# A change to a kernel

A Trainium2 kernel in raw Bass. Each change is traced through the code before it is run; then its result is given, and at the end why.

## The inputs

From the reference program:

~~~python
kernel_name = 'mk_conv_preact_d2_conv_nchw256_r4_df77d2'
~~~

The reference program's inputs, by name, type and shape:

~~~text
x: float32 [8, 64, 16, 16]
L0_conv_in_proj_w: float32 [324, 64]
L0_conv_conv_w: float32 [128, 4]
L0_conv_conv_b: float32 [128]
L0_conv_dt_bias: float32 [4]
L0_conv_A_log: float32 [4]
L0_conv_D: float32 [4]
L0_conv_norm_w: float32 [64]
L0_conv_out_proj_w: float32 [64, 128]
L0_conv_se_w1: float32 [16, 64]
L0_conv_se_b1: float32 [16]
L0_conv_se_w2: float32 [64, 16]
L0_conv_se_b2: float32 [64]
L1_conv_bn1_g: float32 [64]
L1_conv_bn1_b: float32 [64]
L1_conv_bn1_m: float32 [64]
L1_conv_bn1_v: float32 [64]
L1_conv_conv1_w: float32 [64, 64, 3, 3]
L1_conv_bn2_g: float32 [64]
L1_conv_bn2_b: float32 [64]
L1_conv_bn2_m: float32 [64]
L1_conv_bn2_v: float32 [64]
L1_conv_conv2_w: float32 [64, 64, 3, 3]
L1_conv_threshold: float32 [1]
~~~

## The kernel

This version passes the check below. Parts that the changes do not touch are left out, as marked.

~~~python
from contextlib import ExitStack
import numpy as np
import concourse.bass as bass
from concourse import mybir
ALU = mybir.AluOpType
ACT = mybir.ActivationFunctionType
AX = mybir.AxisListType
F32 = mybir.dt.float32
BF16 = mybir.dt.bfloat16
P = 128
BATCH, CH, SIDE = 8, 64, 16
TOK = SIDE * SIDE
HALF_B = BATCH // 2
COLS = HALF_B * TOK
BANK = 512
HEADS, HDIM, NST, TAPS = 4, 16, 32, 4
CHUNK = 64
TILES = BATCH * TOK // P
# ... lines 19 to 25 left out
EPS = 1e-5
MAGIC = 1.5 * 2.0 ** 23
LEVELS = 255.0
# ... lines 29 to 31 left out
V_CBX, V_CBB, V_CBC = 4, 9, 14
V_D, V_NW = 15, 16
V_G1, V_B1, V_M1, V_V1 = 17, 18, 19, 20
V_G2, V_B2, V_M2, V_V2 = 21, 22, 23, 24
V_SB1, V_SB2 = 25, 26
V_TH = 27
V_DTB, V_ALOG = 28, 32
V_PAIR = 36
V_N = 36 + P
K_ID, K_HALF, K_ROW, K_DELTA, K_SEL = 0, 128, 320, 384, 448
K_N = 480
L_1, L_2, L_3, L_N = 0, 64, 96, 128
A_XS, A_B, A_C, A_Z, A_DT = 0, 64, 96, 128, 192
A_TAP = 128
A_N = 208
B_Z0, B_X0, B_O1, B_O2, B_F1, B_F2 = 0, 64, 128, 192, 256, 288
B_N = 416
UP = TAPS - 1 + TOK
def build(nc, x, wa, cw, wb, vec, cst, c1n, c1t, c2t, out):
    with ExitStack() as ctx:
        def sb(name, shape, dt=F32):
            return ctx.enter_context(nc.sbuf_tensor(name, shape, dt))
        def sem(name):
            return ctx.enter_context(nc.semaphore(name))
        x_sb = sb("x_sb", [P, HALF_B, TOK])
        wa_sb = sb("wa_sb", [P, A_N])
        wb_sb = sb("wb_sb", [P, B_N])
        vc = sb("vc", [P, V_N])
        cs = sb("cs", [P, K_N])
        w1n = sb("w1n", [P, W33])
        w1t = sb("w1t", [P, W33])
        w2t = sb("w2t", [P, W33])
        ident = cs[:, K_ID:K_ID + P]
        pair = vc[:, V_PAIR:V_PAIR + P]
        half_ones = cs[:, K_HALF:K_HALF + P]
# ... lines 67 to 70 left out
        st = sb("st", [P, HALF_B, 6])
        mv = sb("mv", [P, HALF_B, 2])
        msq = sb("msq", [P, HALF_B])
# ... lines 74 to 94 left out
        onesq = sb("onesq", [P, P])
        upto = sb("upto", [P, P])
        after = sb("after", [P, P])
# ... lines 98 to 110 left out
        zbf = sb("zbf", [P, BANK], BF16)
        sz = sb("sz", [P, COLS])
        sg0 = sb("sg0", [P, COLS])
        g0 = sb("g0", [P, COLS])
        lxb = sb("lxb", [P, COLS])
        dtw = sb("dtw", [P, IH, HDIM])
        yd = sb("yd", [P, COLS])
        ydx = sb("ydx", [P, COLS])
# ... lines 119 to 134 stand in the diff
        res = sb("res", [P, HALF_B, TOK])
        onep = sb("onep", [P, HALF_B])
        a4 = sb("a4", [P, HALF_B])
        b4 = sb("b4", [P, HALF_B])
        qa = sb("qa", [P, HALF_B, TOK])
        qb = sb("qb", [P, HALF_B, TOK])
        qc = sb("qc", [P, HALF_B, TOK])
        x0_sb = qc[:, :, :].rearrange("p b t -> p (b t)")
        h1 = sb("h1", [P, HALF_B, PSIDE, PSIDE], BF16)
        h2 = sb("h2", [P, HALF_B, PSIDE, PSIDE], BF16)
        o_sb = sb("o_sb", [P, HALF_B, TOK])
        preload = sb("preload", [P, 1])
        wk1 = sb("wk1", [P, 9, CH], BF16)
        wk2 = sb("wk2", [P, 9, CH], BF16)
        wsum = sb("wsum", [P, 4])
        wjunk = sb("wjunk", [P, W33])
        wmv = sb("wmv", [P, 2, 2])
        aw = sb("aw", [P, 2])
        mxs = sb("mxs", [1, CH])
        mxr = sb("mxr", [1, 1])
        sc = sb("sc", [P, 64])
        bnp = sb("bnp", [P, 8])
# ... lines 157 to 172 stand in the diff
        ones_ready, cw_ready, tap_ready, zero_u = (sem(n) for n in ("ones_ready", "cw_ready", "tap_ready", "zero_u"))
        xs_proj, b_proj, c_proj, dt_proj, z_proj, z0_proj, x0_proj = (
            sem(n) for n in ("xs_proj", "b_proj", "c_proj", "dt_proj", "z_proj", "z0_proj", "x0_proj"))
        x_silu, b_silu, c_silu = (sem(n) for n in ("x_silu", "b_silu", "c_silu"))
        a_ready, dt_arg, dt_neg, dt_exp, dt_ready, da_ready, parts_ready = (
            sem(n) for n in ("a_ready", "dt_arg", "dt_neg", "dt_exp", "dt_ready", "da_ready", "parts_ready"))
        row_ready, rows_sb, sums_ready, lx_ready, dl_ready = (
            sem(n) for n in ("row_ready", "rows_sb", "sums_ready", "lx_ready", "dl_ready"))
        spread, scanned = sem("spread"), sem("scanned")
        silu_z, z0_silu, gate_sb, gated0 = sem("silu_z"), sem("z0_silu"), sem("gate_sb"), sem("gated0")
        g_half, g_ready, g_sb, m_ready = (sem(n) for n in ("g_half", "g_ready", "g_sb", "m_ready"))
        dt_wide, prefix_sums, lxb_ready, yd_zero, yd_ready, ydx_ready = (
            sem(n) for n in ("dt_wide", "prefix_sums", "lxb_ready", "yd_zero", "yd_ready", "ydx_ready"))
# ... lines 186 to 194 stand in the diff
            sem(n) for n in ("relu1", "h1_ready", "conv1", "relu2", "h2_ready", "conv2", "o_done"))
        a4_ready, aw_ready, mxr_ready, norm_ready, hard_ready, w_mm, w_copy, w_pool, w_act = (sem(n) for n in ("a4_ready", "aw_ready", "mxr_ready", "norm_ready", "hard_ready", "w_mm", "w_copy", "w_pool", "w_act"))
        std_ready, w_norm, w_int, wq_ready, bn_ready, norm_w_ready, abs_sum, act_sum, w_stats, bn1_ready = (
            sem(n) for n in ("std_ready", "w_norm", "w_int", "wq_ready", "bn_ready", "norm_w_ready", "abs_sum", "act_sum", "w_stats", "bn1_ready"))
        block = ctx.enter_context(nc.Block())
        tiles = [(j, b, k) for j in range(2) for b in range(2) for k in range(2)]
        def tile(j, b, k, h=0):
            return 8 * j + 4 * b + 2 * k + h
        def wide(ap, n):
            return ap.unsqueeze(2).broadcast_to([ap.shape[0], ap.shape[1], n])
        @block.sync
        def _(sp):
            sp.dma_start(x_sb[:, 0:2, :], x[:, 0:2, :]).then_inc(ld_x0, 16)
            sp.dma_start(vc[:, :], vec).then_inc(ld_vec, 16)
            sp.dma_start(wa_sb[:, :], wa).then_inc(ld_wa, 16)
            sp.dma_start(w2t[:, :], c2t).then_inc(ld_w2t, 16)
            sp.dma_start(w1t[:, :], c1t).then_inc(ld_w1t, 16)
# ... lines 212 to 218 left out
        def _(pe):
            mul = nc.tensor.matmul
            def pair_stats(bank, col, turn):
                o = ps[:, bank, col:col + 2 * HALF_B].rearrange("p (b e) -> p b e", e=2)
                pe.wait_ge(mv_ready, turn)
                mul(o, pair, mv[:, :, :], start=True, stop=False)
                pe.wait_ge(msq_ready, turn)
                mul(o[:, :, 1], pair, msq[:, :], start=False, stop=True).then_inc(gm_ready, 1)
            def keep_warm(count, bank=WARM):
                for _ in range(count):
                    mul(ps[:, bank, :], zbf[:, 0:P], zbf[:, :], start=True, stop=True)
# ... lines 230 to 238 left out
            for j in range(2):
                for b in range(2):
# ... lines 241 to 244 left out
                    for k in range(2):
                        col = HEADS * tile(j, b, k)
                        at = TAPS - 1 + P * k
# ... lines 248 to 251 left out
            def half(p):
                return slice(CH * p, CH * p + CH)
            pe.wait_ge(zero_u, 1)
            pe.wait_ge(tap_ready, 1)
            def state_projection(at, bank_col):
                for k in range(TAPS):
                    for h, j, p in halves:
                        for b in range(2):
                            q = 32 * (2 * p + b)
                            last = mul(ps[q:q + 32, BC[j], bank_col:bank_col + TOK], wtap[half(h), k, at:at + 32],
                                       u[half(h), 2 * j + b, k:k + TOK], start=(k == 0), stop=(k == TAPS - 1),
                                       tile_position=(CH * h, q))
# ... lines 264 to 289 left out
            for j in range(2):
                for t in range(4):
                    at = HEADS * (8 * j + 2 * t)
# ... lines 293 to 328 left out
            def gate(bank, at, done):
                for h, j, p in halves:
                    last = mul(ps[half(p), bank[j], :], at[half(h), :], u[half(h), 2 * j:2 * j + 2, TAPS - 1:UP], start=True, stop=True,
                               tile_position=(CH * h, CH * p))
# ... lines 333 to 363 left out
                inner_products(0, b)
            for b in range(2):
                pe.wait_ge(g_half, b + 1)
                inner_products(1, b)
            pe.wait_ge(w_pool, 1)
            pe.wait_ge(w_stats, 2)
# ... lines 370 to 375 stand in the diff
                for q in range(4):
                    p, b = divmod(q, 2)
                    o = ps[32 * q:32 * q + 32, HB, :].rearrange("p (c j e) -> p c j e", j=2, e=CH)[:, :, j, :]
                    for c in (1, 2):
                        mul(o[:, c], bt[:, 2 * j, q, :], x2b[:, c - 1, 2 * j + b, p, :], start=(j == 0 and c == 1), stop=False)
            for j in range(2):
                for q in range(4):
                    p, b = divmod(q, 2)
                    o = ps[32 * q:32 * q + 32, HB, :].rearrange("p (c j e) -> p c j e", j=2, e=CH)[:, :, j, :]
# ... lines 385 to 389 left out
            def inside(j, b):
                for c2 in range(2):
                    s = half(c2)
                    for k in range(2):
                        for e in range(2):
                            for p in range(2):
                                for pr in range(2):
                                    q0 = 64 * p + 32 * pr
                                    i, head = tile(j, b, k, p), 2 * pr + e
                                    col = CHUNK * (2 * b + k)
                                    last = mul(ps[q0:q0 + 32, YA[j][c2], col:col + CHUNK], xdz[s, i, head, :, :], mm[s, i, head, :],
                                               start=(b, k, e) == (0, 0, 0), stop=(b, k, e) == (1, 1, 1), tile_position=(64 * c2, q0))
                return last
            pe.wait_ge(h_ready, 1)
            pe.wait_ge(scanned, 8)
            for j in range(2):
                for p in range(2):
                    for b in range(2):
                        q = 2 * p + b
                        s = slice(32 * q, 32 * q + 32)
                        for c in range(1, 4):
                            col = CHUNK * (4 * j + c)
# ... lines 412 to 487 stand in the diff
                    for far in range(2):
                        b = turn + 2 * far
                        for row in (0, CH):
                            col = CH - row if far else row
                            last = mul(ps[col:col + CH, CONV[turn] + far, 0:TOK], wk[row:row + CH, tap, :],
                                       src[row:row + CH, b, dy:dy + SIDE, dx:dx + SIDE], start=(tap == 0), stop=(tap == 8),
                                       tile_position=(row, col))
                return last
            pe.wait_ge(wq_ready, 1)
            for turn in range(2):
                pe.wait_ge(h1_ready, turn + 1)
                conv(turn, wk1, h1).then_inc(conv1, 1)
            pe.wait_ge(wq_ready, 2)
            for turn in range(2):
                pe.wait_ge(h2_ready, turn + 1)
                conv(turn, wk2, h2).then_inc(conv2, 1)
        @block.scalar
        def _(act):
            go = nc.scalar.activation
# ... lines 507 to 521 left out
            def spread_of(c, w):
# ... lines 523 to 526 left out
                go(wjunk[:, :], w[:, :], ACT.Square, scale=1.0 / W33 ** 0.5, bias=wsum[:, 2 + c:3 + c],
                   accum_out=wmv[:, c, 1:2]).then_inc(w_stats, 1)
# ... lines 529 to 553 left out
            for j in range(2):
                go(xc[:, 2 * j:2 * j + 2, :], ps[:, XS[j], :].rearrange("p (b t) -> p b t", b=2), ACT.Silu,
                   bias=vc[:, V_CBX:V_CBX + 1]).then_inc(x_silu, 1)
            act.wait_ge(w_mm, 2)
            go(sc[:, 1:2], ps[:, STAT, 80:81], ACT.Copy).then_inc(w_copy, 1)
            act.wait_ge(z0_proj, 1)
            for j in range(2):
                go(sg0[:, BANK * j:BANK * j + BANK], ps[:, ZB[j], :], ACT.Silu).then_inc(z0_silu, 1)
            act.wait_ge(bt_ready, 1)
            go(bt[:, :, :, :].rearrange("p c q n -> p (c q n)"), ps[:, BTB, :], ACT.Copy).then_inc(bt_sb, 1)
            act.wait_ge(x0_proj, 1)
            for j in range(2):
                go(x0_sb[:, BANK * j:BANK * j + BANK], ps[:, ZB[j], :], ACT.Copy).then_inc(gate_sb, 1)
            g_by_b = gsb[:, :, :].rearrange("p (j b i) t -> p b j (i t)", j=2, b=2)
            for b in range(2):
                act.wait_ge(g_ready, b + 1)
                go(g_by_b[:, b], ps[:, GB[b], :].rearrange("p (j c) -> p j c", j=2), ACT.Copy).then_inc(g_sb, 1)
            act.wait_ge(w_mm, 3)
            go(sc[:, 12:15], ps[:, STAT, 96:99], ACT.Copy).then_inc(w_copy, 1)
            act.wait_ge(z_proj, 1)
            for j in range(2):
# ... lines 575 to 607 stand in the diff
                go(qc[:, bs, :], ps[:, CONV[turn]:CONV[turn] + 2, 0:TOK], ACT.Relu,
                   scale=bnp[:, 2:3], bias=bnp[:, 3:4]).then_inc(relu2, 1)
        @block.vector
        def _(dve):
            n = [0]
            def seal(ins):
                n[0] += 1
                ins.then_inc(dve_step, 1)
                dve.wait_ge(dve_step, n[0])
            vec_ = nc.vector
            ts, tt, stt = vec_.tensor_scalar, vec_.tensor_tensor, vec_.scalar_tensor_tensor
            def channel_stats(turn):
                for b in range(HALF_B):
                    last = vec_.bn_aggr(mv[:, b, :], st[:, b, :])
                last.then_inc(mv_ready, 1)
                dve.wait_ge(mv_ready, turn)
                tt(msq[:, :], mv[:, :, 0], mv[:, :, 0], ALU.mult).then_inc(msq_ready, 1)
            def group_stats(bank, col, turn):
                g = ps[:, bank, col:col + 2 * HALF_B].rearrange("p (b e) -> p b e", e=2)
                dve.wait_ge(gm_ready, turn)
                seal(vec_.tensor_copy(gmean[:, :], g[:, :, 0]))
                seal(stt(gvar[:, :], gmean[:, :], -1.0, gmean[:, :], ALU.mult, ALU.mult))
                stt(gvar[:, :], g[:, :, 1], EPS, gvar[:, :], ALU.add, ALU.add).then_inc(var_ready, 1)
# ... lines 631 to 637 stand in the diff
                dve.wait_ge(ld, 16)
                for b in (2 * m, 2 * m + 1):
                    last = vec_.bn_stats(st[:, b, :], x_sb[:, b, :])
            seal(last)
            channel_stats(1)
            group_stats(STAT, 0, 1)
# ... lines 644 to 646 left out
            for b in (0, 2):
                ts(u[:, b, TAPS - 1:UP], x_sb[:, b, :], rstd[:, b:b + 1], nbias[:, b:b + 1], ALU.mult, ALU.add).then_inc(u_dve, 1)
            dve.wait_ge(ld_wa, 16)
            dve.wait_ge(cw_ready, 1)
            tt(wtap[:, :, :], ps[:, CWB, :].rearrange("p (k c) -> p k c", k=TAPS),
               wa_sb[:, 0:A_TAP].unsqueeze(1).broadcast_to([P, TAPS, A_TAP]), ALU.mult).then_inc(tap_ready, 1)
            dve.wait_ge(ld_w1n, 16)
            vec_.tensor_reduce(aw[:, 1:2], w1n[:, :], AX.X, ALU.max, apply_absolute_value=True).then_inc(aw_ready, 1)
# ... lines 655 to 676 left out
            def parts(step):
                for c2 in range(2):
# ... lines 679 to 681 left out
                    if step == 0:
                        ins = vec_.tensor_copy(damp[s, :, c2, 0, :], d)
                    elif step == 1:
                        ins = tt(r3, d, damp[s, :, c2, 0, :], ALU.subtract)
                    elif step == 2:
                        ins = vec_.tensor_copy(damp[s, :, c2, 1, :], r3)
                    else:
                        ins = tt(damp[s, :, c2, 2, :], r3, damp[s, :, c2, 1, :], ALU.subtract).then_inc(parts_ready, 1)
# ... lines 690 to 735 left out
            def blocks(j, b):
                i4 = slice(8 * j + 4 * b, 8 * j + 4 * b + 4)
                g = gsb[:, i4, :].unsqueeze(2).broadcast_to([P, 4, HEADS, CHUNK])
                tt(mm[:, i4, :, :], ell[:, j, :, b, :, :], g, ALU.mult).then_inc(m_ready, 1)
            def decayed(j):
                at = slice(BANK * j, BANK * j + BANK)
                later = lambda ap: ap.rearrange("p (b t) -> p b t", b=2)[:, :, CHUNK:TOK]
                dve.wait_ge(yi_ready, 2)
                tt(later(yd[:, at]), ps[:, YI[0]:YI[0] + 2, TOK * j + CHUNK:TOK * j + TOK], later(lxb[:, at]), ALU.mult).then_inc(yd_ready, 1)
                dve.wait_ge(yd_ready, j + 1)
                stt(ydx[:, at], xc[:, 2 * j:2 * j + 2, :].rearrange("p b t -> p (b t)"), vc[:, V_D:V_D + 1], yd[:, at],
                    ALU.mult, ALU.add).then_inc(ydx_ready, 1)
            def gated_y(j):
                at = slice(BANK * j, BANK * j + BANK)
                dve.wait_ge(ya_ready, j + 1)
                dve.wait_ge(ydx_ready, j + 1)
                by_chunk = "p (m c t) -> p m c t"
                a0 = YA[j][0]
                seal(tt(y1[:, at].rearrange(by_chunk, c=2, t=CHUNK),
# ... lines 755 to 787 stand in the diff
            decayed(0)
            dve.wait_ge(silu_z, 2)
# ... lines 790 to 823 stand in the diff
            dve.wait_ge(nbias_ready, 2)
# ... lines 825 to 830 stand in the diff
                return ts(qb[:, bs, :], qa[:, bs, :], 0.0, LEVELS, ALU.max, ALU.min)
# ... lines 832 to 843 stand in the diff
            seal(last)
            for turn, bs in enumerate(ROUNDS):
                dve.wait_ge(relu2, turn + 1)
                seal(ts(qb[:, bs, :], qc[:, bs, :], LEVELS, MAGIC, ALU.min, ALU.add))
# ... lines 848 to 858 stand in the diff
            n = [0]
            def seal(ins):
                n[0] += 1
                ins.then_inc(pool_step, 1)
                pool.wait_ge(pool_step, n[0])
            gp = nc.gpsimd
            gp.memset(onesq[:, :], 1.0).then_inc(ones_ready, 1)
            pool.wait_ge(ones_ready, 1)
            seal(gp.memset(mhalf[:, :], -0.5))
            seal(gp.memset(dam[:, :], 0.0))
            gp.memset(damp[:, :, :, :, :], 0.0).then_inc(zero_dam, 1)
            pool.wait_ge(zero_dam, 1)
            gp.memset(xdz[:, :, :, :, :], 0.0).then_inc(zero_xdz, 1)
# ... lines 872 to 878 stand in the diff
            pool.wait_ge(var_ready, 1)
            gp.tensor_tensor(rstd[:, :], gvar[:, :], mhalf[:, :], ALU.pow).then_inc(rstd_ready, 1)
            pool.wait_ge(rstd_ready, 1)
            pool.wait_ge(ld_cst, 16)
            gp.affine_select(upto[:, :], half_ones, [[1, P]], ALU.is_ge, 0.0, base=0, channel_multiplier=-1)
            gp.affine_select(after[:, :], half_ones, [[-1, P]], ALU.is_gt, 0.0, base=0, channel_multiplier=1)
            gp.affine_select(after2[:, :], onesq[:, :], [[-1, P]], ALU.is_gt, 0.0, base=0, channel_multiplier=1).then_inc(masks_ready, 1)
            pool.wait_ge(masks_ready, 1)
            gp.tensor_scalar(rsel[:, :], cs[:, K_ROW:K_ROW + CHUNK], 1.0, 0.0, ALU.mult, ALU.add).then_inc(sel_ready, 1)
            pool.wait_ge(sel_ready, 1)
            gp.tensor_scalar(sel[:, :, :].rearrange("p e (c s) -> p (e c) s", c=2), wide(cs[0:SELK, K_SEL:K_SEL + 2 * GRP], CHUNK),
                             1.0, 0.0, ALU.mult, ALU.add).then_inc(sel_ready, 1)
            pool.wait_ge(sel_ready, 2)
            gp.tensor_scalar(delta[:, :].rearrange("p (e t) -> p e t", t=CHUNK),
                             cs[:, K_DELTA:K_DELTA + CHUNK].unsqueeze(1).broadcast_to([P, 8, CHUNK]),
                             1.0, 0.0, ALU.mult, ALU.add).then_inc(delta_ready, 1)
            pool.wait_ge(delta_ready, 1)
            pool.wait_ge(dt_ready, 1)
            gp.tensor_scalar(dtw[:, :, :], wide(dtp[:, :], HDIM), 1.0, 0.0, ALU.mult, ALU.add).then_inc(dt_wide, 1)
# ... lines 898 to 908 stand in the diff
            pool.wait_ge(w_copy, 2)
            pool.wait_ge(w_stats, 2)
            seal(gp.tensor_tensor(sc[:, 1:2], sc[:, 1:2], sc[:, 34:35], ALU.pow))
            seal(gp.tensor_tensor(sc[:, 2:3], sc[:, 0:1], sc[:, 1:2], ALU.mult))
            gp.tensor_tensor(sc[:, 24:25], vc[:, V_TH:V_TH + 1], sc[:, 2:3], ALU.subtract).then_inc(norm_ready, 1)
            pool.wait_ge(hard_ready, 1)
            gp.tensor_scalar(sc[:, 9:11], wmv[:, :, 0], sc[:, 8:9], None, ALU.mult).then_inc(w_pool, 1)
            pool.wait_ge(w_pool, 1)
            seal(gp.tensor_scalar(bnp[:, 4:5], vc[:, V_V1:V_V1 + 1], EPS, None, ALU.add))
# ... lines 918 to 935 left out
            gp.tensor_scalar(sc[:, 16:18], sc[:, 6:8], sc[:, 8:9], None, ALU.mult).then_inc(w_pool, 1)
            pool.wait_ge(w_pool, 2)
            pool.wait_ge(gate_sb, 2)
            for m in range(2):
                at = slice(BANK * m, BANK * m + BANK)
                gp.tensor_tensor(g0[:, at], sg0[:, at], x0_sb[:, at], ALU.mult).then_inc(gated0, 1)
                pool.wait_ge(gated0, m + 1)
            pool.wait_ge(w_copy, 4)
            seal(gp.tensor_scalar(sc[:, 36:37], sc[:, 12:13], float(W33), -1.0, ALU.mult, ALU.add))
            seal(gp.tensor_tensor(sc[:, 36:37], sc[:, 36:37], sc[:, 34:35], ALU.pow))
            seal(gp.tensor_scalar(sc[:, 38:40], sc[:, 18:20], sc[:, 36:37], None, ALU.mult))
            seal(gp.tensor_tensor(sc[:, 38:40], sc[:, 38:40], sc[:, 32:34], ALU.pow))
# ... lines 948 to 960 stand in the diff
            pool.wait_ge(var_ready, 2)
            gp.tensor_tensor(rstd[:, :], gvar[:, :], mhalf[:, :], ALU.pow).then_inc(rstd_ready, 1)
def constants():
    c = np.zeros((P, K_N), np.float32)
    r = np.arange(P)
    c[:, K_ID:K_ID + P] = np.eye(P)
    c[:, K_HALF:K_HALF + P] = r[:, None] // 64 == r[None] // 64
    c[:, K_HALF + P:K_HALF + P + CH] = r[:, None] < 64
# ... lines 969 to 980 left out
def kernel(x, L0_conv_in_proj_w, L0_conv_conv_w, L0_conv_conv_b, L0_conv_dt_bias, L0_conv_A_log, L0_conv_D, L0_conv_norm_w,
# ... lines 982 to 991 left out
    for h in range(2):
# ... lines 993 to 997 left out
        for j in range(2):
            at = A_DT + 8 * j + 4 * (h ^ j)
# ... lines 1000 to 1015 left out
    vec[0:32, V_SB1] = np.tile(np.asarray(L0_conv_se_b1), 2)
# ... lines 1017 to 1036 left out
~~~

## The check

Each version is built for the chip and then run in the instruction-level simulator with its race detector on. The run must end, and the outputs must be finite and agree with the reference within bounds. A version can fail by a data race, a semaphore race, a deadlock, NaN or inf, wrong values, a read of memory that it has not written, or a refusal by the build. The simulator fills memory that was never written with NaN and refuses most reads of bytes that still belong to an earlier tile.

## Change 1, to the kernel above

~~~diff
--- before.py
+++ after.py
@@ -119,16 +119,21 @@
         y1 = sb("y1", [P, COLS])
         yg = sb("yg", [P, COLS])
         ysq = sb("ysq", [P, COLS])
-        ms = sb("ms", [P, TILES])
-        sd = sb("sd", [P, TILES])
         r0 = sb("r0", [P, TILES])
         rt = sb("rt", [P, TILES])
         rr = sb("rr", [P, TILES])
-        on = sb("on", [P, TILES, CH])
-        wo2 = sb("wo2", [P, 2, P])
+        yn = sb("yn", [P, COLS])
+        wo2 = sb("wo2", [P, CH])
+        epsc = sb("epsc", [1, 8])
+        ysum = sb("ysum", [P, HALF_B])
+        osq = sb("osq", [P, HALF_B])
+        oxs = sb("oxs", [P, HALF_B])
+        mom = sb("mom", [P, HALF_B, 2])
+        mt = sb("mt", [P, HALF_B])
+        junk_a = sb("junk_a", [P, TOK])
+        junk_v = sb("junk_v", [P, TOK])
         g0s = sb("g0s", [P, HALF_B])
         s4 = sb("s4", [P, HALF_B])
-        ones = sb("ones", [P, 1])
         f1 = sb("f1", [32, HALF_B])
         sg = sb("sg", [P, HALF_B])
         x1 = sb("x1", [P, HALF_B, TOK])
@@ -157,16 +162,16 @@
         ps = ctx.enter_context(nc.psum_tensor("ps", [P, 8, BANK], F32))
         XS, BC, DTB, STAT, WARM, CWB = (0, 1), (2, 3), 4, 7, 6, 0
         LXB, SPREAD, GB, ZB, XTB, BTB = (5, 6), (5, 6), (2, 3), (2, 3), (0, 1), 4
-        HB, YI, YA, OUT_T, SSQ, PO = 4, (5, 6), ((0, 1), (2, 3)), (5, 6), (0, 2), (4, 7)
-        SE, CONV = (0, 1), (2, 5)
+        HB, YI, YA, SSQ, RB, PO = 4, (5, 6), ((0, 1), (2, 3)), (0, 2), ((5, 6), (1, 3)), (4, 7)
+        SE, OSUM, CONV = (0, 1), (0, 6), (2, 5)
         ROUNDS = (slice(0, 4, 2), slice(1, 4, 2))
         ld_x0, ld_x1, ld_wa, ld_cw, ld_vec, ld_cst, ld_wb = (
             sem(n) for n in ("ld_x0", "ld_x1", "ld_wa", "ld_cw", "ld_vec", "ld_cst", "ld_wb"))
         ld_w1n, ld_w1t, ld_w2t = (sem(n) for n in ("ld_w1n", "ld_w1t", "ld_w2t"))
         st_out = sem("st_out")
         dve_step, pool_step = sem("dve_step"), sem("pool_step")
-        zero_bf, zero_dam, zero_xdz, zero_conv, masks_ready = (
-            sem(n) for n in ("zero_bf", "zero_dam", "zero_xdz", "zero_conv", "masks_ready"))
+        zero_bf, zero_dam, zero_xdz, zero_conv, zero_eps, masks_ready = (
+            sem(n) for n in ("zero_bf", "zero_dam", "zero_xdz", "zero_conv", "zero_eps", "masks_ready"))
         sel_ready, delta_ready = sem("sel_ready"), sem("delta_ready")
         mv_ready, msq_ready, gm_ready, var_ready, rstd_ready, nbias_ready, u_dve, u_act = (
             sem(n) for n in ("mv_ready", "msq_ready", "gm_ready", "var_ready", "rstd_ready", "nbias_ready", "u_dve", "u_act"))
@@ -186,9 +191,10 @@
         xt_ready, bt_ready, bt_sb, xd_ready, x2_ready = (
             sem(n) for n in ("xt_ready", "bt_ready", "bt_sb", "xd_ready", "x2_ready"))
         s_ready, h_ready, yi_ready, ya_ready = (sem(n) for n in ("s_ready", "h_ready", "yi_ready", "ya_ready"))
-        yg_ready, ysq_ready, out_t, ssq_ready, ms_ready, sd_ready, on_ready, o_ready = (
-            sem(n) for n in ("yg_ready", "ysq_ready", "out_t", "ssq_ready", "ms_ready", "sd_ready", "on_ready", "o_ready"))
-        rr_ready, g0_sum, osum_ready = sem("rr_ready"), sem("g0_sum"), sem("osum_ready")
+        yg_ready, ysq_ready, ssq_ready, r0_ready, rr_ready, rr_wide, yn_ready, o_ready = (
+            sem(n) for n in ("yg_ready", "ysq_ready", "ssq_ready", "r0_ready", "rr_ready", "rr_wide", "yn_ready", "o_ready"))
+        g0_sum, osum_ready, osq_ready, oxs_ready, mom_ready = (
+            sem(n) for n in ("g0_sum", "osum_ready", "osq_ready", "oxs_ready", "mom_ready"))
         s4_ready, f1_ready, f1_sb, f2_ready, sg_ready, x1_ready = (
             sem(n) for n in ("s4_ready", "f1_ready", "f1_sb", "f2_ready", "sg_ready", "x1_ready"))
         relu1, h1_ready, conv1, relu2, h2_ready, conv2, o_done = (
@@ -370,6 +376,8 @@
             mul(ps[:, STAT, 96:99], half_ones, sc[:, 8:11], start=True, stop=True).then_inc(w_mm, 1)
             pe.wait_ge(g_sb, 2)
             gate(ZB, wa_sb[:, A_Z:A_Z + CH], z_proj)
+            pe.wait_ge(scanned, 8)
+            keep_warm(6, SPREAD[1])
             pe.wait_ge(bt_sb, 1)
             pe.wait_ge(x2_ready, 6)
             for j in range(2):
@@ -412,76 +420,86 @@
                             last = mul(ps[half(p), YI[b], col:col + CHUNK], hc[s, c - 1, j, :],
                                        csilu[s, j, CHUNK * c:CHUNK * c + CHUNK], start=True, stop=True, tile_position=(32 * q, 64 * p))
                 last.then_inc(yi_ready, 1)
-            pe.wait_ge(xd_ready, 4)
-            pe.wait_ge(m_ready, 1)
-            inside(0, 0)
-            pe.wait_ge(m_ready, 2)
-            inside(0, 1).then_inc(ya_ready, 1)
-            pe.wait_ge(w_pool, 2)
-            mul(ps[:, STAT, 112:114], half_ones, sc[:, 16:18], start=True, stop=True).then_inc(w_mm, 1)
-            pe.wait_ge(silu_z, 2)
-            pe.wait_ge(m_ready, 3)
-            inside(1, 0)
             def gated_share(j):
                 for p in range(2):
                     h = p ^ j
                     mul(ps[half(h), PO[j], :], wb_sb[half(p), B_O1:B_O1 + CH], g0[half(p), BANK * j:BANK * j + BANK],
                         start=True, stop=False, tile_position=(CH * p, CH * h))
             def squares(j):
+                pe.wait_ge(yg_ready, j + 1)
+                mul(ps[:, SSQ[j], 0:8], onesq[0:1, :], epsc[:, :], start=True, stop=False)
                 pe.wait_ge(ysq_ready, j + 1)
                 for t in range(4):
                     at = slice(BANK * j + P * t, BANK * j + P * t + P)
-                    last = mul(ps[:, SSQ[j], 2 * t:2 * t + 2], ysq[:, at], cs[:, K_HALF + CH * j:K_HALF + CH * j + P:CH], start=True, stop=True)
+                    last = mul(ps[:, SSQ[j], 2 * t:2 * t + 2], ysq[:, at], cs[:, K_HALF + CH * j:K_HALF + CH * j + P:CH], start=False, stop=(t == 3))
                 last.then_inc(ssq_ready, 1)
-            def project(j):
-                for t in range(4):
-                    at = slice(BANK * j + P * t, BANK * j + P * t + P)
-                    last = mul(ps[:, OUT_T[j], P * t:P * t + P], yg[:, at], wo2[:, j, :], start=True, stop=True)
-                last.then_inc(out_t, 1)
-            squares(0)
+            def widen(j, b):
+                for k in range(2):
+                    for p in range(2):
+                        i = tile(j, b, k, p ^ j)
+                        last = mul(ps[half(p), RB[j][b], P * k:P * k + P], rr[:, i:i + 1].broadcast_to([P, CH]), ident, start=True, stop=True)
+                last.then_inc(rr_wide, 1)
+            def project(j, b):
+                pe.wait_ge(yn_ready, 2 * j + b + 1)
+                for p in range(2):
+                    h = p ^ j
+                    at = BANK * j + TOK * b
+                    last = mul(ps[half(h), PO[j], TOK * b:TOK * b + TOK], wo2[half(p), :], yn[half(p), at:at + TOK],
+                               start=False, stop=(b == 1), tile_position=(CH * p, CH * h))
+                last.then_inc(o_ready, 1)
+            def out_sums(j):
+                for p in range(2):
+                    h = p ^ j
+                    mul(ps[half(h), OSUM[j], 16:18], wb_sb[half(p), B_O1:B_O1 + CH], g0s[half(p), 2 * j:2 * j + 2],
+                        start=True, stop=False, tile_position=(CH * p, CH * h))
+                    last = mul(ps[half(h), OSUM[j], 16:18], wo2[half(p), :], ysum[half(p), 2 * j:2 * j + 2],
+                               start=False, stop=True, tile_position=(CH * p, CH * h))
+                last.then_inc(osum_ready, 1)
+            pe.wait_ge(xd_ready, 4)
+            pe.wait_ge(m_ready, 1)
+            inside(0, 0)
+            pe.wait_ge(m_ready, 2)
+            inside(0, 1).then_inc(ya_ready, 1)
+            pe.wait_ge(gated0, 2)
+            gated_share(0)
+            pe.wait_ge(m_ready, 3)
+            inside(1, 0)
+            pe.wait_ge(w_pool, 2)
+            mul(ps[:, STAT, 112:114], half_ones, sc[:, 16:18], start=True, stop=True).then_inc(w_mm, 1)
             pe.wait_ge(m_ready, 4)
             inside(1, 1).then_inc(ya_ready, 1)
-            pe.wait_ge(norm_w_ready, 1)
-            pe.wait_ge(yd_ready, 2)
-            project(0)
-            pe.wait_ge(gated0, 2)
-            gated_share(0)
-            squares(1)
-            project(1)
+            pe.wait_ge(zero_eps, 1)
+            squares(0)
             pe.wait_ge(w_copy, 4)
             gated_share(1)
-            def out_sums(j):
-                pe.wait_ge(on_ready, j + 1)
-                for p in range(2):
-                    h = p ^ j
-                    mul(ps[half(h), SE[j], 16:18], wb_sb[half(p), B_O1:B_O1 + CH], g0s[half(p), 2 * j:2 * j + 2], start=True, stop=False,
-                        tile_position=(CH * p, CH * h))
-                for b in range(2):
-                    for k in range(2):
-                        i = tile(j, b, k)
-                        last = mul(ps[:, SE[j], 16 + b:17 + b], on[:, i:i + 2, :].rearrange("p h e -> p (h e)"), ones[:, :],
-                                   start=False, stop=(b, k) == (1, 1))
-                last.then_inc(osum_ready, 1)
-            def back(j, *ts):
-                for t in ts:
-                    i = 8 * j + 2 * t
-                    last = mul(ps[:, PO[j], P * t:P * t + P], on[:, i:i + 2, :].rearrange("p h e -> p (h e)"), ident,
-                               start=False, stop=(t == 3))
-                return last
-            pe.wait_ge(yg_ready, 2)
+            keep_warm(2, YA[0][1])
+            squares(1)
+            pe.wait_ge(rr_ready, 1)
+            widen(0, 0)
+            widen(0, 1)
+            pe.wait_ge(norm_w_ready, 1)
+            project(0, 0)
+            pe.wait_ge(rr_ready, 2)
+            widen(1, 0)
+            widen(1, 1)
+            project(0, 1)
+            project(1, 0)
             pe.wait_ge(g0_sum, 2)
+            pe.wait_ge(yn_ready, 4)
             out_sums(0)
             out_sums(1)
-            back(0, 0, 1)
+            project(1, 1)
             pe.wait_ge(s4_ready, 1)
-            mul(ps[0:32, SE[0], 0:4], wb_sb[:, B_F1:B_F1 + 32], s4[:, :], start=True, stop=True).then_inc(f1_ready, 1)
-            back(0, 2, 3).then_inc(o_ready, 1)
+            mul(ps[0:32, SE[1], 0:4], wb_sb[:, B_F1:B_F1 + 32], s4[:, :], start=True, stop=True).then_inc(f1_ready, 1)
+            sums2 = ps[:, SE[0], 24:24 + 2 * HALF_B].rearrange("p (b e) -> p b e", e=2)
+            mul(sums2, pair, mv[:, :, :], start=True, stop=False)
+            mul(sums2[:, :, 1], pair, msq[:, :], start=False, stop=False)
             pe.wait_ge(f1_sb, 1)
-            mul(ps[:, SE[1], 0:4], wb_sb[0:32, B_F2:B_F2 + P], f1[:, :], start=True, stop=True).then_inc(f2_ready, 1)
-            back(1, 0, 1, 2, 3).then_inc(o_ready, 1)
-            keep_warm(11)
-            pair_stats(SE[0], 8, 2)
-            keep_warm(15)
+            mul(ps[:, SE[1], 4:8], wb_sb[0:32, B_F2:B_F2 + P], f1[:, :], start=True, stop=True).then_inc(f2_ready, 1)
+            keep_warm(4, CONV[0])
+            pe.wait_ge(mom_ready, 4)
+            mul(sums2, pair, mom[:, :, :], start=False, stop=True).then_inc(gm_ready, 1)
+            keep_warm(16, CONV[0])
             def conv(turn, wk, src):
                 for tap in range(9):
                     dy, dx = divmod(tap, 3)
@@ -575,33 +593,42 @@
                 go(sz[:, BANK * j:BANK * j + BANK], ps[:, ZB[j], :], ACT.Silu).then_inc(silu_z, 1)
             act.wait_ge(s_ready, 1)
             go(hc[:, :, :, :].rearrange("p c j e -> p (c j e)"), ps[:, HB, 0:6 * CH], ACT.Copy).then_inc(h_ready, 1)
+            go(preload[:, :], vc[:, V_V1:V_V1 + 1], ACT.Abs_reciprocal_sqrt)
             act.wait_ge(w_mm, 4)
             go(sc[:, 18:20], ps[:, STAT, 112:114], ACT.Copy).then_inc(w_copy, 1)
-            go(preload[:, :], vc[:, V_V1:V_V1 + 1], ACT.Sqrt)
-            def signed_weights(c, w, wk):
-                act.wait_ge(w_int, c + 1)
-                go(wk[:, :, :].rearrange("p a c -> p (a c)"), w[:, :], ACT.Copy, scale=2.0, bias=-LEVELS).then_inc(wq_ready, 1)
-            for j in range(2):
+            def squared(j):
                 act.wait_ge(yg_ready, j + 1)
                 go(ysq[:, BANK * j:BANK * j + BANK], yg[:, BANK * j:BANK * j + BANK], ACT.Square).then_inc(ysq_ready, 1)
-                act.wait_ge(ms_ready, j + 1)
-                go(sd[:, 8 * j:8 * j + 8], ms[:, 8 * j:8 * j + 8], ACT.Sqrt).then_inc(sd_ready, 1)
+            def first_root(j):
+                act.wait_ge(ssq_ready, j + 1)
+                go(r0[:, 8 * j:8 * j + 8], ps[:, SSQ[j], 0:8], ACT.Abs_reciprocal_sqrt, scale=1.0 / CH).then_inc(r0_ready, 1)
+            def out_square(b):
+                act.wait_ge(o_ready, 2 * (b // 2) + 2)
+                go(junk_a[:, :], ps[:, PO[b // 2], TOK * (b % 2):TOK * (b % 2) + TOK], ACT.Square,
+                   accum_out=osq[:, b:b + 1]).then_inc(osq_ready, 1)
+                act.wait_ge(osq_ready, b + 1)
+            squared(0)
+            first_root(0)
+            squared(1)
+            first_root(1)
             go(preload[:, :], vc[:, V_V1:V_V1 + 1], ACT.Sigmoid)
             act.wait_ge(w_pool, 1)
             go(sc[:, 26:27], sc[:, 24:25], ACT.Sigmoid, scale=-1.0).then_inc(w_act, 1)
+            out_square(0)
+            out_square(1)
+            out_square(2)
+            act.wait_ge(f1_ready, 1)
+            go(f1[:, :], ps[0:32, SE[1], 0:4], ACT.Relu, scale=1.0 / TOK, bias=vc[0:32, V_SB1:V_SB1 + 1]).then_inc(f1_sb, 1)
+            out_square(3)
+            act.wait_ge(f2_ready, 1)
+            go(sg[:, :], ps[:, SE[1], 4:8], ACT.Sigmoid, bias=vc[:, V_SB2:V_SB2 + 1]).then_inc(sg_ready, 1)
             act.wait_ge(std_ready, 1)
             for c, (w, ld) in enumerate(((w1t, ld_w1t), (w2t, ld_w2t))):
                 act.wait_ge(ld, 16)
-                go(w[:, :], w[:, :], ACT.Identity, scale=sc[:, 40 + c:41 + c], bias=sc[:, 44 + c:45 + c]).then_inc(w_norm, 1)
-            act.wait_ge(f1_ready, 1)
-            go(f1[:, :], ps[0:32, SE[0], 0:4], ACT.Relu, scale=1.0 / TOK, bias=vc[0:32, V_SB1:V_SB1 + 1]).then_inc(f1_sb, 1)
-            act.wait_ge(f2_ready, 1)
-            go(sg[:, :], ps[:, SE[1], 0:4], ACT.Sigmoid, bias=vc[:, V_SB2:V_SB2 + 1]).then_inc(sg_ready, 1)
-            signed_weights(0, w1t, wk1)
+                go(w[:, :], w[:, :], ACT.Relu, scale=sc[:, 40 + c:41 + c], bias=sc[:, 44 + c:45 + c]).then_inc(w_norm, 1)
             act.wait_ge(a4_ready, 2)
             for b in (2, 3):
                 go(qa[:, b, :], x1[:, b, :], ACT.Relu, scale=a4[:, b:b + 1], bias=b4[:, b:b + 1]).then_inc(relu1, 1)
-            signed_weights(1, w2t, wk2)
             act.wait_ge(bn_ready, 1)
             for turn, bs in enumerate(ROUNDS):
                 act.wait_ge(conv1, turn + 1)
@@ -631,7 +658,6 @@
             def negative_bias(turn):
                 dve.wait_ge(rstd_ready, turn)
                 stt(nbias[:, :], gmean[:, :], -1.0, rstd[:, :], ALU.mult, ALU.mult).then_inc(nbias_ready, 1)
-            vec_.memset(ones[:, :], 1.0)
             vec_.memset(u[:, :, 0:TAPS - 1], 0.0).then_inc(zero_u, 1)
             vec_.memset(zbf[:, :], 0.0).then_inc(zero_bf, 1)
             for m, ld in enumerate((ld_x0, ld_x1)):
@@ -755,33 +781,36 @@
                         ps[:, a0:a0 + 2, 0:4 * CHUNK].rearrange("p c (m t) -> p m c t", t=CHUNK),
                         ydx[:, at].rearrange(by_chunk, c=2, t=CHUNK), ALU.add))
                 tt(yg[:, at], y1[:, at], sz[:, at], ALU.mult).then_inc(yg_ready, 1)
-            def integer_weights(c, w):
+            def integer_weights(c, w, wk):
                 dve.wait_ge(w_norm, c + 1)
-                seal(ts(w[:, :], w[:, :], 1.0, -1.0, ALU.min, ALU.max))
-                seal(ts(w[:, :], w[:, :], 1.0, LEVELS / 2, ALU.add, ALU.mult))
-                ts(w[:, :], w[:, :], MAGIC, MAGIC, ALU.add, ALU.subtract).then_inc(w_int, 1)
+                seal(ts(w[:, :], w[:, :], LEVELS, MAGIC, ALU.min, ALU.add))
+                ts(wk[:, :, :].rearrange("p a c -> p (a c)"), w[:, :], MAGIC, LEVELS / 2, ALU.subtract, ALU.subtract).then_inc(wq_ready, 1)
             def gate_sums(j):
                 dve.wait_ge(gated0, j + 1)
                 vec_.tensor_reduce(g0s[:, 2 * j:2 * j + 2], g0[:, BANK * j:BANK * j + BANK].rearrange("p (b t) -> p b t", b=2),
                                    AX.X, ALU.add).then_inc(g0_sum, 1)
-            def mean_square(j):
-                dve.wait_ge(ssq_ready, j + 1)
-                ts(ms[:, 8 * j:8 * j + 8], ps[:, SSQ[j], 0:8], 1.0 / CH, EPS, ALU.mult, ALU.add).then_inc(ms_ready, 1)
-            def normalize(j):
+            def root(j):
                 at = slice(8 * j, 8 * j + 8)
-                dve.wait_ge(sd_ready, j + 1)
-                seal(vec_.reciprocal(r0[:, at], sd[:, at]))
-                seal(tt(rt[:, at], ms[:, at], r0[:, at], ALU.mult))
+                dve.wait_ge(r0_ready, j + 1)
+                seal(stt(rt[:, at], ps[:, SSQ[j], 0:8], -0.5 / CH, r0[:, at], ALU.mult, ALU.mult))
                 seal(tt(rt[:, at], rt[:, at], r0[:, at], ALU.mult))
-                seal(ts(rt[:, at], rt[:, at], -0.5, 1.5, ALU.mult, ALU.add))
-                tt(rr[:, at], rt[:, at], r0[:, at], ALU.mult).then_inc(rr_ready, 1)
-                dve.wait_ge(rr_ready, j + 1)
-                dve.wait_ge(out_t, j + 1)
-                tt(on[:, at, :], ps[:, OUT_T[j], :].rearrange("p (i e) -> p i e", e=CH), wide(rr[:, at], CH), ALU.mult).then_inc(on_ready, 1)
+                stt(rr[:, at], rt[:, at], 1.5, r0[:, at], ALU.add, ALU.mult).then_inc(rr_ready, 1)
+            def normalize(j, b):
+                at = slice(BANK * j + TOK * b, BANK * j + TOK * b + TOK)
+                dve.wait_ge(rr_wide, 2 * j + b + 1)
+                stt(yn[:, at], ps[:, RB[j][b], 0:TOK], 1.0, yg[:, at], ALU.mult, ALU.mult,
+                    accum_out=ysum[:, 2 * j + b:2 * j + b + 1]).then_inc(yn_ready, 1)
+            def out_times_x(b):
+                dve.wait_ge(o_ready, 2 * (b // 2) + 2)
+                stt(junk_v[:, :], ps[:, PO[b // 2], TOK * (b % 2):TOK * (b % 2) + TOK], 1.0, x_sb[:, b, :], ALU.mult, ALU.mult,
+                    accum_out=oxs[:, b:b + 1]).then_inc(oxs_ready, 1)
+                dve.wait_ge(oxs_ready, b + 1)
             dve.wait_ge(g_sb, 2)
             blocks(0, 0)
             blocks(0, 1)
             blocks(1, 0)
+            gate_sums(0)
+            gate_sums(1)
             dve.wait_ge(yd_zero, 1)
             dve.wait_ge(lxb_ready, 2)
             dve.wait_ge(scanned, 8)
@@ -790,34 +819,34 @@
             gated_y(0)
             blocks(1, 1)
             decayed(1)
-            mean_square(0)
             gated_y(1)
-            normalize(0)
-            gate_sums(0)
-            gate_sums(1)
-            mean_square(1)
-            normalize(1)
+            root(0)
+            root(1)
+            normalize(0, 0)
+            normalize(0, 1)
+            normalize(1, 0)
+            normalize(1, 1)
+            out_times_x(0)
             dve.wait_ge(osum_ready, 2)
-            for j in range(2):
-                last = vec_.tensor_copy(s4[:, 2 * j:2 * j + 2], ps[:, SE[j], 16:18])
-            last.then_inc(s4_ready, 1)
-            integer_weights(0, w1t)
-            dve.wait_ge(sg_ready, 1)
+            vec_.tensor_copy(s4[:, :].rearrange("p (j b) -> p j b", j=2), ps[:, OSUM[0]:OSUM[1] + 1:OSUM[1] - OSUM[0], 16:18]).then_inc(s4_ready, 1)
+            for b in range(1, HALF_B):
+                out_times_x(b)
             def residual(b):
-                if b % 2 == 0:
-                    dve.wait_ge(o_ready, b // 2 + 1)
                 stt(x1[:, b, :], ps[:, PO[b // 2], TOK * (b % 2):TOK * (b % 2) + TOK], sg[:, b:b + 1], x_sb[:, b, :],
                     ALU.mult, ALU.add).then_inc(x1_ready, 1)
+            dve.wait_ge(s4_ready, 1)
+            dve.wait_ge(sg_ready, 1)
+            stt(mom[:, :, 0], s4[:, :], 1.0 / TOK, sg[:, :], ALU.mult, ALU.mult).then_inc(mom_ready, 1)
+            dve.wait_ge(osq_ready, 4)
+            stt(mt[:, :], osq[:, :], 0.5, sg[:, :], ALU.mult, ALU.mult).then_inc(mom_ready, 1)
+            dve.wait_ge(mom_ready, 2)
+            tt(mt[:, :], mt[:, :], oxs[:, :], ALU.add).then_inc(mom_ready, 1)
+            dve.wait_ge(mom_ready, 3)
+            stt(mom[:, :, 1], mt[:, :], 2.0 / TOK, sg[:, :], ALU.mult, ALU.mult).then_inc(mom_ready, 1)
             residual(0)
-            for b in range(HALF_B):
-                if b < HALF_B - 1:
-                    residual(b + 1)
-                dve.wait_ge(x1_ready, b + 1)
-                last = vec_.bn_stats(st[:, b, :], x1[:, b, :])
-            seal(last)
-            channel_stats(2)
-            group_stats(SE[0], 8, 2)
-            integer_weights(1, w2t)
+            group_stats(SE[0], 24, 2)
+            for b in (2, 1, 3):
+                residual(b)
             negative_bias(2)
             dve.wait_ge(bn1_ready, 1)
             ts(a4[:, :], rstd[:, :], bnp[:, 0:1], None, ALU.mult).then_inc(a4_ready, 1)
@@ -825,6 +854,7 @@
             ts(b4[:, :], nbias[:, :], bnp[:, 0:1], bnp[:, 1:2], ALU.mult, ALU.add).then_inc(a4_ready, 1)
             dve.wait_ge(a4_ready, 2)
             dve.wait_ge(zero_conv, 1)
+            dve.wait_ge(x1_ready, 4)
             def bn_affine(b):
                 return ts(qa[:, b, :], x1[:, b, :], a4[:, b:b + 1], b4[:, b:b + 1], ALU.mult, ALU.add)
             def clip(bs):
@@ -832,12 +862,14 @@
             def round_off(bs):
                 ts(h1[:, bs, 1:1 + SIDE, 1:1 + SIDE], qb[:, bs, :].rearrange("p b (y x) -> p b y x", x=SIDE), MAGIC, MAGIC,
                    ALU.add, ALU.subtract).then_inc(h1_ready, 1)
+            integer_weights(0, w1t, wk1)
             bn_affine(0)
             seal(bn_affine(1))
             for turn, bs in enumerate(ROUNDS):
                 dve.wait_ge(relu1, turn + 1)
                 seal(clip(bs))
                 round_off(bs)
+            integer_weights(1, w2t, wk2)
             seal(ts(onep[:, :], rstd[:, :], 1.0, None, ALU.add))
             for b in range(HALF_B):
                 last = ts(res[:, b, :], x1[:, b, :], onep[:, b:b + 1], nbias[:, b:b + 1], ALU.mult, ALU.add)
@@ -848,11 +880,11 @@
                 ts(h2[:, bs, 1:1 + SIDE, 1:1 + SIDE], qb[:, bs, :].rearrange("p b (y x) -> p b y x", x=SIDE), MAGIC, None,
                    ALU.subtract).then_inc(h2_ready, 1)
             dve.wait_ge(conv2, 1)
-            stt(o_sb[:, ROUNDS[0], :], ps[:, CONV[0]:CONV[0] + 2, 0:TOK], 1.0 / (LEVELS * LEVELS), res[:, ROUNDS[0], :],
+            stt(o_sb[:, ROUNDS[0], :], ps[:, CONV[0]:CONV[0] + 2, 0:TOK], 2.0 / (LEVELS * LEVELS), res[:, ROUNDS[0], :],
                 ALU.mult, ALU.add).then_inc(o_done, 1)
             dve.wait_ge(conv2, 2)
             for far in range(2):
-                stt(o_sb[:, 1 + 2 * far, :], ps[:, CONV[1] + far, 0:TOK], 1.0 / (LEVELS * LEVELS), res[:, 1 + 2 * far, :],
+                stt(o_sb[:, 1 + 2 * far, :], ps[:, CONV[1] + far, 0:TOK], 2.0 / (LEVELS * LEVELS), res[:, 1 + 2 * far, :],
                     ALU.mult, ALU.add).then_inc(o_done, 1)
         @block.gpsimd
         def _(pool):
@@ -872,7 +904,8 @@
             pool.wait_ge(zero_xdz, 1)
             gp.memset(yd[:, :].rearrange("p (b t) -> p b t", t=TOK)[:, :, 0:CHUNK], 0.0).then_inc(yd_zero, 1)
             pool.wait_ge(yd_zero, 1)
-            seal(gp.memset(wo2[:, :, :], 0.0))
+            gp.memset(epsc[:, :], CH * EPS).then_inc(zero_eps, 1)
+            pool.wait_ge(zero_eps, 1)
             gp.memset(h1[:, :, :, :], 0.0)
             gp.memset(h2[:, :, :, :], 0.0).then_inc(zero_conv, 1)
             pool.wait_ge(zero_conv, 1)
@@ -898,11 +931,7 @@
             pool.wait_ge(dt_wide, 1)
             pool.wait_ge(ld_vec, 16)
             pool.wait_ge(ld_wb, 16)
-            for j in range(2):
-                for p in range(2):
-                    s, h = slice(CH * p, CH * p + CH), p ^ j
-                    ins = gp.tensor_scalar(wo2[s, j, CH * h:CH * h + CH], wb_sb[s, B_O2:B_O2 + CH], vc[s, V_NW:V_NW + 1], None, ALU.mult)
-            ins.then_inc(norm_w_ready, 1)
+            gp.tensor_scalar(wo2[:, :], wb_sb[:, B_O2:B_O2 + CH], vc[:, V_NW:V_NW + 1], None, ALU.mult).then_inc(norm_w_ready, 1)
             pool.wait_ge(norm_w_ready, 1)
             seal(gp.memset(sc[:, 32:34], 0.5))
             seal(gp.memset(sc[:, 34:36], -1.0))
@@ -948,13 +977,15 @@
             seal(gp.tensor_scalar(sc[:, 38:40], sc[:, 38:40], 1e-6, None, ALU.add))
             seal(gp.tensor_tensor(sc[:, 40:42], sc[:, 38:40], sc[:, 34:36], ALU.pow))
             seal(gp.tensor_tensor(sc[:, 42:44], sc[:, 4:6], sc[:, 34:36], ALU.mult))
-            gp.tensor_tensor(sc[:, 44:46], sc[:, 42:44], sc[:, 40:42], ALU.mult).then_inc(std_ready, 1)
+            seal(gp.tensor_tensor(sc[:, 44:46], sc[:, 42:44], sc[:, 40:42], ALU.mult))
+            seal(gp.tensor_scalar(sc[:, 40:42], sc[:, 40:42], LEVELS / 2, None, ALU.mult))
+            gp.tensor_scalar(sc[:, 44:46], sc[:, 44:46], 1.0, LEVELS / 2, ALU.add, ALU.mult).then_inc(std_ready, 1)
             pool.wait_ge(std_ready, 1)
             pool.wait_ge(w_act, 1)
             seal(gp.tensor_tensor(sc[:, 27:28], sc[:, 8:9], sc[:, 26:27], ALU.subtract))
             seal(gp.tensor_tensor(sc[:, 27:28], sc[:, 27:28], sc[:, 26:27], ALU.add))
             seal(gp.tensor_tensor(bnp[:, 2:3], bnp[:, 5:6], sc[:, 27:28], ALU.mult))
-            seal(gp.tensor_scalar(bnp[:, 2:3], bnp[:, 2:3], 1.0 / LEVELS, None, ALU.mult))
+            seal(gp.tensor_scalar(bnp[:, 2:3], bnp[:, 2:3], 2.0 / LEVELS, None, ALU.mult))
             seal(gp.tensor_tensor(bnp[:, 3:4], bnp[:, 7:8], sc[:, 27:28], ALU.mult))
             gp.tensor_scalar(bnp[:, 3:4], bnp[:, 3:4], LEVELS, None, ALU.mult).then_inc(bn_ready, 1)
             pool.wait_ge(bn_ready, 1)
~~~

### Trace

1. Hunks in order.
 - Buffers: `ms, sd, on, ones` go. `yn, epsc, ysum, osq, oxs, mom, mt, junk_a, junk_v` arrive, and `wo2` becomes [P,64].
 - Banks: OUT_T goes. RB=((5,6),(1,3)) and OSUM=(0,6) arrive.
 - Semaphores: `zero_eps, r0_ready, rr_wide, yn_ready, osq_ready, oxs_ready, mom_ready` arrive. `out_t, ms_ready, sd_ready, on_ready` go.
 - PE: a warm-up on bank 6, eps in `squares`, `widen`, `project(j,b)`, `out_sums`, and second-turn statistics built from moments. The `silu_z` and `yd_ready` waits go.
 - ACT: `Abs_reciprocal_sqrt`, `out_square`, and weights through Relu.
 - DVE: `root`, `normalize(j,b)`, `out_times_x`, moments, `integer_weights` writing bf16.
 - Pool: `epsc`, smaller `wo2`, rescaled `sc` and `bnp`.

2. SBUF growth: `on` frees 4096 bytes and `yn` takes 4096. `wo2` shrinks by 768, and the two junk tiles add 2048. Net growth is about 1.3 KiB; the total cannot be formed.

3. `keep_warm(6, SPREAD[1])` writes bank 6 after `scanned` 8 but before `h_ready`. Could an earlier reader of bank 6 be live? `scanned` covers the spread users. An ACT reader of LXB would precede the g copies, since no ACT lines are left out between x_silu and the sz loop, and PE has already passed `g_sb` 2. The producer of `lxb` itself is in left-out lines. The printed code shows no live reader.

4. PE drops `silu_z` 2 before `inside(1,0)`, which writes banks 2 and 3 that the sz Silu reads. What else orders them? ACT issues both sz Silus before `hc`, whose completion gives `h_ready`. PE waited `h_ready` 1 before YI. The ACT queue is strict FIFO, and the passing code signals a run of instructions with one last increment (`last.then_inc(mv_ready, 1)`). `h_ready` closes it.

5. `gated_share(0)` starts bank 4 before `inside(1,0)`. The previous reader of HB=4 is `hc`, covered by `h_ready`. Progress: `gated0` 2 needs Pool past `w_pool` 2 and `gate_sb` 2, both from work ahead of this point. PE then gives w_mm 4, ACT copies it, and `squared(0)` follows. DVE's `gate_sums`, now earlier, needs only `gated0`. No printed cycle.

6. `squares(0)`: waits `yg_ready` 1, so the reads of YA[0] banks 0 and 1 are over. The eps matmul sets bits on columns 0:8; t=0..3 then add to columns 0:2, 2:4, 4:6 and 6:8 with start=False. `epsc` holds CH*EPS, written before `zero_eps`; `onesq` is earlier on Pool behind `ones_ready`. `squares(1)` uses bank 2 after `yg_ready` 2. The warm-up on bank 1 follows `yg_ready` 1.

7. ACT `first_root` reads SSQ[j] with scale 1/CH. DVE `root` reads the same bank only after `r0_ready`. Newton: rt=-0.5·m·r0, then ·r0, then (+1.5)·r0, which is correct.

8. `widen`: lhsT is a rr column broadcast to [128,64], rhs `ident`, so every output partition holds rr[n] at column n. Does half(p) take the right column? For j=1 the selector starts at K_HALF+64: column h=0 sums partitions 64..127, so h=p^1. `tile(j,b,k,p^j)` agrees: j=1,b=1,k=1,p=1 gives 14. Banks 5 and 6 were read by `decayed`, ahead of `rr_ready` 1 on DVE; banks 1 and 3 are free after `yg_ready` 2. Each start clears bits only, and nothing accumulates into these columns.

9. `normalize` has one PSUM input and one SBUF input, which is legal. DVE runs root(0), root(1), then four normalizes. PE does widen(0,*), project(0,0) on `yn_ready` 1, then `rr_ready` 2, widen(1,*), project(0,1), project(1,0), all already promised. Project adds onto `gated_share` columns whose bits are set; `o_ready` reaches 2 after bank 4 is full and 4 after bank 7.

10. `out_sums`: bank 0 was last read by `root(0)`, bank 6 by `normalize(0,1)`; `yn_ready` 4 covers both. The `s4` copy takes `0:7:6`, banks 0 and 6, giving columns 2j+b. `ysum` and `g0s` are complete.

11. f1 goes to bank 1 columns 0:4, f2 to 4:8 after `f1_sb`. `sums2` opens in bank 0 at 24:32 after `s4_ready`; no start in bank 0 intervenes, because the warm-ups use bank 2. `mv` and `msq` still hold x's statistics. mom0 = s4·sg/TOK; mom1 = (0.5·osq·sg+oxs)·2·sg/TOK, the increment of the second moment. `gm_ready` reaches 2 here, as `group_stats` expects.

12. Cycle check: PE waits `mom_ready` 4; DVE waits `sg_ready` and `osq_ready` 4; ACT runs out_square(2) on `o_ready` 4, f1, out_square(3), then f2's sigmoid. PE has issued f1 and f2 by then. It ends.

13. Can ACT and DVE read one bank together? `out_square(0)` and `out_times_x(0)` both start on `o_ready` 2 and read bank 4; bank 7 repeats this. The Trainium skill's PSUM page says read against read on one bank and quadrant collides on silicon. Nothing orders these two. Both only read settled data, so no bytes are at stake as a memory race; whether the check counts two reads is not shown. It stays open as the main risk. `residual(0)` follows `osq_ready` 4, so it adds none.

14. x1: ACT reads x1[2:4] after `a4_ready` 2, which DVE raises after all residuals in its order, as with the last-increment pattern. DVE itself waits `x1_ready` 4 before bn_affine.

15. Weights: Relu(127.5·(s·w+b+1)), min 255, round by MAGIC, minus 127.5. The results are half the old values: odd multiples of 0.5 up to 127.5, which fit 8 significant bits in bf16. The factors 2/LEVELS and 2/LEVELS² restore scale; the `bnp` bias is untouched. Pool seals `sc[:, 44:46]` before rescaling 40:42 and 44:46. `wq_ready` rises 1 then 2 from DVE before PE needs each.

16. `accum_out` on scalar_tensor_tensor must be a plain sum for `ysum` and `oxs`; the printed code has no earlier DVE use, and the pages do not give the reduction operator. `Abs_reciprocal_sqrt` is likewise new, with Newton behind it.

17. Weighing: banks, bits, counts and algebra close. Remaining doubts are the read-read overlap of step 13, first met if counted, then the accumulator meaning. The riskiest new access is `inside(1,0)` without `silu_z`, closed by `then_inc(h_ready, 1)`. A pass is forecast.

Verdict before the run: it passes the check (chance of passing: 73 in 100).

### Result

The version failed with a data race.

~~~text
PsumBankConflict: PSUM bank conflict (core 0): Activation READ(ps) and the earlier DVE READ(ps) both use PSUM bank 4, partitions 0-31, and nothing orders them: the earlier instruction is DVE instruction #91 and engine Activation is only synchronized with DVE instructions through #88.
Prior Instruction I-1062 : DVE TensorScalarPtr wait:S[o_ready]>=2 out=[dt.float32@junk_v_set:[[256, 128], [1, 256]], dt.float32@oxs_set:[[4, 128], [1, 1]]] in=[dt.float32@ps_set+2048:[[4096, 128], [1, 256]], 1, dt.float32@x_sb_set:[[1024, 128], [1, 256]]] op0=AluOpType.mult reverse0=False op1=AluOpType.mult reverse1=False apply_transpose=False is_tensor_scalar_addr=False is_scalar_tensor_tensor=True is_tensor_tensor_scan=False negate_second_output=False  update:S[oxs_ready]++1
Current Instruction I-863 : ACT Activation wait:S[o_ready]>=2 out=[dt.float32@junk_a_set:[[256, 128], [1, 256]], dt.float32@osq_set:[[4, 128], [1, 1]]] in=[dt.float32@ps_set+2048:[[4096, 128], [1, 256]], 0, 1, 0] func=ActivationFunctionType.Square  update:S[osq_ready]++1
~~~

## Trying a fix

Step 13 found it: Activation I-863 is `out_square(0)`, DVE I-1062 (#91) is `out_times_x(0)`; both wait `o_ready` 2 and read bank 4, Activation being synchronized only through DVE #88. Bank 7 repeats it at `o_ready` 4. DVE must wait for both squares of each bank.

~~~diff
--- before.py
+++ after.py
@@ -803,4 +803,5 @@
             def out_times_x(b):
                 dve.wait_ge(o_ready, 2 * (b // 2) + 2)
+                dve.wait_ge(osq_ready, 2 * (b // 2) + 2)
                 stt(junk_v[:, :], ps[:, PO[b // 2], TOK * (b % 2):TOK * (b % 2) + TOK], 1.0, x_sb[:, b, :], ALU.mult, ALU.mult,
                     accum_out=oxs[:, b:b + 1]).then_inc(oxs_ready, 1)
~~~

With `osq_ready` 2 before bank 4 and 4 before bank 7, each DVE read follows every ACT read there. No cycle appears: `out_square(3)` needs `f1_ready`, hence `s4_ready`, which DVE raises before `out_times_x(2)`. No count or buffer changes. What remains is what the first failure kept from being checked, chiefly the accumulators' meaning, the moments and the bf16 weights, so a pass is likely but not certain. Chance of passing: 80 in 100.

The patched version passed the check.

The run confirms that the added wait in `out_times_x` removes the reported conflict and that the rest of the change passes the check; the patched version was not run on a chip. It cures the fault: each bank holds two batches, so waiting for both squares is no more order than that bank needs. Given up is the overlap of ACT's squares with DVE's products on the same bank; a square of bank 7 may still run beside a product of bank 4. `out_times_x(2)` and `out_times_x(3)` now also wait behind `out_square(3)`, hence behind `f1_ready`.

## Why change 1 failed

The deciding rule is in both the message and the Trainium skill's PSUM page: two engines on one bank and quadrant collide, reads against reads included. A count that releases both readers orders each after PE, but not one after the other.

Before the change only DVE read the `PO` banks after the projections, in `residual`, so `o_ready` was order enough. A run on the chip would be harmed when the reads overlap: a collision is error status 1004 and colliding reads mostly return wrong data, and here they feed `osq` and `oxs`.

The trace in hindsight. Step 13 kept the overlap open as the main risk, but played it down with "Both only read settled data, so no bytes are at stake as a memory race". That holds for ordinary memory, not for a PSUM bank: by the page it cited, the data of the reads were at stake. The remark "whether the check counts two reads is not shown" was true of the check's text, which lists a data race without naming bank conflicts; the result shows that the check counts them.

The printed lines sufficed to settle it, since the `osq_ready` and `oxs_ready` waits inside the two functions each concern only their own engine. Step 17 then wrote that the banks close, although step 13 had left this one open and step 17 itself still listed it among the doubts, and it named `inside(1,0)` the riskiest new access, although step 13 had called the overlap the main risk. Step 16's doubt about the accumulator did not come true: the patched version passed with `accum_out` unchanged.

To carry over. When a change lets ScalarE and VectorE read the same PSUM bank and quadrant, look for waits, direct or through a third engine, that put one read after the other, because on trn2 reads of one bank and quadrant by two engines conflict just as a read and a write do. A semaphore value that both engines wait for gives no such order by itself.
